# A change to a kernel

A Trainium2 kernel in raw Bass. Each change is traced through the code before it is run; then its result is given, and at the end why.

## The inputs

From the reference program:

~~~python
kernel_name = 'mk_xattn_ffn_d2_seqx_r4_e7d21c'
~~~

The reference program's inputs, by name, type and shape:

~~~text
x: float32 [4, 1024, 256]
ctx_1024: float32 [4, 154, 256]
mask_Bx1x1xS2_ik0: int32 [4, 1, 1, 154]
L0_xattn_W: float32 [256, 512]
L0_xattn_b: float32 [256]
L0_ffn_Wg: float32 [8, 256]
L0_ffn_W1: float32 [8, 512, 256]
L0_ffn_W2: float32 [8, 256, 512]
L0_ffn_W3: float32 [8, 512, 256]
L1_xattn_W_out: float32 [256, 256]
L1_ffn_w_gate: float32 [768, 256]
L1_ffn_w_up: float32 [768, 256]
L1_ffn_w_down: float32 [256, 768]
~~~

## The kernel

This version passes the check below. Parts that the changes do not touch are left out, as marked.

~~~python
from contextlib import ExitStack
import numpy as np
import concourse.bass as bass
from concourse import mybir
F32 = mybir.dt.float32
F32R = mybir.dt.float32r
BF16 = mybir.dt.bfloat16
I32 = mybir.dt.int32
U32 = mybir.dt.uint32
I16 = mybir.dt.int16
U16 = mybir.dt.uint16
ALU = mybir.AluOpType
ACT = mybir.ActivationFunctionType
AX = mybir.AxisListType
P = 128
B, L, D = 4, 1024, 256
N = B * L
NT = N // P
BT = L // P
DC = D // P
S2 = 154
SR = S2 - P
E, CAP, H = 8, 512, 512
HC = H // P
CT = CAP // P
SEG = P // E
ROW = D + E
HEADS, HD = 16, 16
# ... lines 29 to 32 left out
EPS = 1e-5
STEP = 4
NS = NT // STEP
# ... lines 36 to 38 left out
FW = 2 * TB
UP = (NS - 1, NS - 2) + tuple(range(NS - 2))
KEPT = NS - 2
# ... lines 42 to 66 stand in the diff
    return c, digits
def attention_layouts(ctx, mask):
    heads = ctx.reshape(B, S2, HEADS, HD)
# ... lines 70 to 80 left out
    mcol = np.zeros((P, B, 2), np.int32)
# ... lines 82 to 86 left out
    sel = np.zeros((P, 2), np.float32)
# ... lines 88 to 91 left out
class Chain:
    def __init__(self, eng, sem):
        self.eng, self.sem, self.n = eng, sem, 0
    def step(self, ins):
        ins.then_inc(self.sem, 1)
        self.n += 1
    def wait(self):
        self.eng.wait_ge(self.sem, self.n)
    def link(self, ins):
        self.step(ins)
        self.wait()
def skewed(eng, n, ahead, behind):
# ... lines 104 to 112 left out
def skewed2(eng, n, ahead, behind):
# ... lines 114 to 129 left out
        for j in range(k):
            body(i * k + j, j)
def paired(eng, n, body):
# ... lines 133 to 138 stand in the diff
    ch.step(dve.tensor_tensor(tmp, stats[:, :, 1], stats[:, :, 4], ALU.subtract))
    ch.link(dve.tensor_tensor(var, stats[:, :, 2], stats[:, :, 5], ALU.add))
    ch.step(dve.tensor_scalar(var, var, 1.0 / D, EPS, ALU.mult, ALU.add))
    ch.link(dve.tensor_tensor(tmp, tmp, tmp, ALU.mult))
    ch.link(dve.scalar_tensor_tensor(var, tmp, 0.25, var, ALU.mult, ALU.add))
def norm_rstd(dve, ch, root, var, rstd, tmp):
    ch.link(dve.reciprocal(rstd, root))
    ch.link(dve.tensor_tensor(tmp, rstd, rstd, ALU.mult))
    ch.link(dve.tensor_tensor(tmp, tmp, var, ALU.mult))
    ch.link(dve.tensor_scalar(tmp, tmp, -0.5, 1.5, ALU.mult, ALU.add))
    ch.link(dve.tensor_tensor(rstd, rstd, tmp, ALU.mult))
# ... lines 150 to 152 left out
    for _ in range(3):
# ... lines 154 to 156 left out
def build(nc, a, out):
    with ExitStack() as ctx:
        def sem(name):
            return ctx.enter_context(nc.semaphore(name))
        def sb(stack, name, shape, dt=F32):
            return stack.enter_context(nc.sbuf_tensor(name, shape, dt))
        bank = [ctx.enter_context(nc.psum_tensor(f"bank{i}", [P, 1024], F32)) for i in range(4)]
        x3_dram = nc.dram_tensor("x3_dram", (N, D), F32, kind="Internal").ap()
        x2_dram = nc.dram_tensor("x2_dram", (N, D), F32, kind="Internal").ap()
        xs_dram = nc.dram_tensor("xs_dram", (KEPT, P, 2 * DC * STEP * P), F32R, kind="Internal").ap()
        p_dram = nc.dram_tensor("p_dram", (SPILL, P, 2 * STEP * P), F32, kind="Internal").ap()
        row_dram = nc.dram_tensor("row_dram", (N, ROW), F32, kind="Internal").ap()
        def tiles(dram):
            return dram.rearrange("(t p) d -> p t d", p=P)
        cst = sb(ctx, "cst", [P, C_END])
        ident = cst[:, C_ID:C_ID + P]
        ones = cst[:, C_ONE:C_ONE + P]
        stats = sb(ctx, "stats", [P, NT, 6])
        mean = sb(ctx, "mean", [P, NT])
        rstd = sb(ctx, "rstd", [P, NT])
        var = sb(ctx, "var", [P, NT])
        root = sb(ctx, "root", [P, NT])
        tmp = sb(ctx, "tmp", [P, NT])
        idx = sb(ctx, "idx", [P, E, CT], U32)
# ... lines 181 to 186 left out
        xr = sb(ctx, "xr", [P, NT, D])
        resid = ctx.enter_context(ExitStack())
        PR, G, GH, MW, SW = HEADS // 2, 4, 4, 32, 64
        NKB, NKH = GH, 6
        K0, Kr0 = sb(resid, "K0", [P, PR, 2, P], F32R), sb(resid, "Kr0", [P, G, 2, P], F32R)
        Kb0 = sb(resid, "Kb0", [P, G, GH, S2], BF16)
        kbm, any16 = sb(resid, "kbm", [P, B, S2]), sb(resid, "any16", [P, B])
        bic, sel = sb(resid, "bic", [P, B, 2]), sb(resid, "sel", [P, 2])
        identb, identr = sb(resid, "identb", [P, P], BF16), sb(resid, "identr", [P, P], F32R)
        k_in, k_set, k_kb, k_hi, k_lo, w_in = (sem("key_" + n) for n in "in set kb hi lo w".split())
        g_mask, g_mk = sem("g_mask"), sem("g_mk")
        def key_loads(eng, raw, b):
            eng.dma_start(raw[0][:], a["kx"][b]).then_inc(k_in, 16)
            eng.dma_start(raw[1][:], a["kb"][b]).then_inc(k_in, 16)
# ... lines 201 to 204 left out
        def masked_keys(dve, raw, Kb, b):
            dve.wait_ge(k_in, 32 * (b + 1))
            for j in range(GH):
                rows = slice(j * MW, (j + 1) * MW)
                dve.tensor_tensor(Kb[rows, :, j, :], raw[1][rows], kbm[rows, b:b + 1, :].broadcast_to([MW, G, S2]), ALU.mult).then_inc(k_kb, 1)
        def key_heads(act, raw, K, Kr, b, h):
            rows = slice(h * SW, (h + 1) * SW)
            act.wait_ge(k_in, 32 * (b + 1))
            act.activation(K[rows, :, h, :], raw[0][rows, :, 0:P], ACT.Copy, scale=any16[rows, b:b + 1]).then_inc(k_hi, 1)
            for o in range(2):
                act.activation(key_tail(Kr, rows, h, o), raw_tail(raw[0], rows, o), ACT.Copy, scale=any16[rows, b:b + 1]).then_inc(k_hi, 1)
        def key_remainders(dve, raw, K, Kr, b, h):
            rows = slice(h * SW + 32, h * SW + 48)
            dve.wait_ge(k_hi, NKH * b + 3 * h + 3)
            dve.scalar_tensor_tensor(K[rows, :, h, :], raw[0][rows, :, 0:P], any16[rows, b:b + 1], K[rows, :, h, :].bitcast(F32),
                                     ALU.mult, ALU.subtract).then_inc(k_lo, 1)
            for o in range(2):
                dve.scalar_tensor_tensor(key_tail(Kr, rows, h, o), raw_tail(raw[0], rows, o), any16[rows, b:b + 1],
# ... lines 223 to 458 stand in the diff
        f_w, f_dve = sem("f_w"), sem("f_dve")
        WE = DC * H
        flat = xr[:].rearrange("p t d -> p (t d)")
        w = [flat[:, i * 3 * WE:(i + 1) * 3 * WE].rearrange("p (m w) -> p m w", m=3) for i in range(2)]
        h = flat[:, 6 * WE:6 * WE + HC * CAP].rearrange("p (c t) -> p c t", c=HC)
        e_w = [sem(f"e_w{i}") for i in range(2)]
        def expert_weights(eng, e, i):
            for m, name in enumerate(("w1T", "w3T", "w2T")):
                eng.dma_start(w[i][:, m, :].rearrange("p (c h) -> p c h", c=HC if m == 2 else DC),
                              a[name][bass.ds(e, 1)].rearrange("o (c p) h -> p (o c) h", p=P)).then_inc(e_w[i], 16)
        with ExitStack() as st:
            digits = sb(st, "digits", [P, 3 * DIGITS + 1], I32)
            above = [sb(st, f"above{j}", [P, 2 * P]) for j in range(3)]
# ... lines 472 to 478 stand in the diff
            slot, wt = sb(st, "slot", [P, 2 * P]), sb(st, "wt", [P, 2 * P])
            pick = sb(st, "pick", [P, 2 * P])
            small = sb(st, "small", [P, 32])
            sums = sb(st, "sums", [P, 2])
            thr = sb(st, "thr", [P, 1], I32)
            emax = sb(st, "emax", [1, E])
# ... lines 485 to 489 left out
            hot_lo = sb(st, "hot_lo", [P, 2, 16, 2 * P], BF16)
            wT = sb(st, "wT", [P, NT, E])
# ... lines 492 to 527 stand in the diff
                    ch.link(dve.tensor_scalar(sgn, bank[1][:, 0:1], CAP - 0.5, None, ALU.is_lt))
                    ch.link(dve.tensor_scalar(want, sgn, float(N - 2 * CAP + 1), float(CAP), ALU.mult, ALU.add))
                    ch.link(dve.tensor_scalar(sgn, sgn, -2.0, 1.0, ALU.mult, ALU.add))
# ... lines 531 to 533 left out
                    def narrowed(n, pattern, unit, tests):
                        dve.tensor_tensor(cand[:, 0:tests], thr[:].broadcast_to([P, tests]), pattern, ALU.bitwise_or).then_inc(d_tot, 1)
                        dve.wait_ge(d_tot, n * 4 + 1)
# ... lines 537 to 540 left out
                        dve.tensor_scalar(got[:, 0:tests], bank[1][:, 0:tests], want, 0.0, ALU.is_ge, ALU.add,
                                          accum_out=cnt).then_inc(d_tot, 1)
                        dve.wait_ge(d_tot, n * 4 + 2)
                        dve.tensor_tensor(cnt.bitcast(I32), cnt, unit, ALU.mult).then_inc(d_tot, 1)
                        dve.wait_ge(d_tot, n * 4 + 3)
                        dve.tensor_tensor(thr[:], thr[:], cnt.bitcast(I32), ALU.bitwise_or).then_inc(d_tot, 1)
                        dve.wait_ge(d_tot, n * 4 + 4)
                    with dve.Fori(0, DIGITS, 1) as n:
                        narrowed(n, digits[:, bass.ds(n * 3, 3)], cst[:, bass.ds(n * 2 + C_BITS + 1, 1)], 3)
                    narrowed(DIGITS, digits[:, 3 * DIGITS:], cst[:, C_BITS + 30:C_BITS + 31], 1)
                    ch.link(dve.tensor_tensor(star, sgn, thr[:, 0:1].bitcast(F32), ALU.mult))
# ... lines 552 to 558 stand in the diff
                    ch.step(dve.tensor_tensor_reduce(junk[:, 0:E], maxb[:], cst[:, C_IND:C_IND + E], -1.0, 0.0,
                                                     ALU.mult, ALU.add, accum_out=negmax))
# ... lines 561 to 590 left out
                    ch.wait()
                    ch.link(dve.tensor_scalar(hot_lo[:, 0], hot_lo[:, 1], cst[:, C_ROW:C_ROW + 1], None, ALU.mult))
# ... lines 593 to 600 stand in the diff
                    dve.scalar_tensor_tensor(idx32[:], tok[:, :, 1, :], float(P),
                                             junk[0:32, 0:P].rearrange("p (e l) -> p e l", e=E), ALU.mult,
# ... lines 603 to 610 stand in the diff
                    def halves(dst, src):
                        for k in range(2):
# ... lines 613 to 625 left out
                    pe.matmul(bank[3][:, 2:4], blk, sums[:], start=True, stop=True).then_inc(d_pe, 1)
# ... lines 627 to 631 left out
                    halves(bank[2], wt).then_inc(d_pe, 1)
                    pe.wait_ge(d_cnt, CB + 7)
# ... lines 634 to 640 stand in the diff
                    mm.then_inc(d_pe, 1)
        l0.close()
        with ExitStack() as st:
# ... lines 644 to 677 left out
            K = [K0, sb(st, "K1", [P, PR, 2, P], F32R)]
# ... lines 679 to 724 left out
            TURN = {use: (n % 2, n // 2) for n, use in enumerate(TB_USES)}
# ... lines 726 to 832 left out
                def added(s):
                    i, n = TURN["wo", s, 0]
                    x = xr[:, s * QT:(s + 1) * QT, :]
                    dve.wait_ge(full[i], n + 1)
                    dve.tensor_tensor(x, x, pair[i][:].rearrange("p (k d) -> p k d", k=QT), ALU.add).then_inc(done[i], 1)
# ... lines 838 to 904 left out
                def turned(s, f):
                    if s < NQ:
                        i, n = TURN["qt", s, f]
                        act.wait_ge(full[i], n + 1)
                        if s >= 2:
                            act.wait_ge(s_full, (s - 1) * UNITS)
                        act.copy(qT[s % 2][:, 2 * f:2 * f + 2, :, :].rearrange("p n k t -> p (n k t)"), pair[i][:]).then_inc(done[i], 1)
# ... lines 912 to 1150 left out
                xnT = sb(first, "xnT", [P, NS, FW])
# ... lines 1152 to 1361 left out
                def added(i):
                    dve.wait_ge(m_t, (i + 1) * PAIRS)
                    dve.wait_ge(m_x[i % 2], 16 * (i // 2) + 16)
                    if i >= 2:
                        dve.wait_ge(m_out[i % 2], 16 * (i // 2))
                    dve.scalar_tensor_tensor(y[i % 2], bank[i % 2][:], qs[:, 2:3], x3[i % 2][:], ALU.mult, ALU.add).then_inc(m_y, 1)
# ... lines 1368 to 1709 left out
    def turned(w):
        return np.ascontiguousarray(np.swapaxes(np.asarray(w), -1, -2))
    cst, digits = constants()
# ... lines 1713 to 1732 left out
~~~

## The check

Each version is built for the chip and then run in the instruction-level simulator with its race detector on. The run must end, and the outputs must be finite and agree with the reference within bounds. A version can fail by a data race, a semaphore race, a deadlock, NaN or inf, wrong values, a read of memory that it has not written, or a refusal by the build. The simulator fills memory that was never written with NaN and refuses most reads of bytes that still belong to an earlier tile.

## Change 1, to the kernel above

~~~diff
--- before.py
+++ after.py
@@ -42,25 +42,24 @@
 SPILL = 6
 DOWN = (5, 7, 6, 2, 3, 4, 0, 1)
 QMAX = 32767.0
-C_ID, C_BLK, C_TRI = 0, P, 2 * P
-C_IND = 3 * P
+C_ID, C_ONE, C_BLK, C_TRI = 0, P, 2 * P, 3 * P
+C_IND = 4 * P
 C_BITS = C_IND + E
 C_ROW = C_BITS + 31
 C_TILE = C_ROW + 1
-C_ONE = C_TILE + 2 * P
-C_END = C_ONE + P
+C_END = C_TILE + 2 * P
 def constants():
     p = np.arange(P)
     c = np.zeros((P, C_END), np.float32)
-    same = p[:, None] // SEG == p[None, :] // SEG
+    expert, pair = p % E, 4 * (p // E % 4) + p // 32
+    same = expert[:, None] == expert[None, :]
     c[:, C_ID:C_ID + P] = np.eye(P)
     c[:, C_BLK:C_BLK + P] = same
-    c[:, C_TRI:C_TRI + P] = same & (p[:, None] < p[None, :])
-    c[:, C_IND:C_IND + E] = p[:, None] // SEG == np.arange(E)
+    c[:, C_TRI:C_TRI + P] = same & (pair[:, None] < pair[None, :])
+    c[:, C_IND:C_IND + E] = expert[:, None] == np.arange(E)
     c[:, C_BITS:C_BITS + 31] = 2.0 ** np.arange(30, -1, -1)
     c[:, C_ROW] = p
-    k, e, j = np.meshgrid(np.arange(2), np.arange(E), np.arange(SEG), indexing="ij")
-    c[:, C_TILE:C_TILE + 2 * P] = (2 * j + k).reshape(-1)
+    c[:, C_TILE:C_TILE + 2 * P] = (2 * pair + np.arange(2)[:, None]).reshape(-1)
     c[:, C_ONE:C_ONE + P] = 1.0
     digit = (np.arange(1, 4) << (29 - 2 * np.arange(DIGITS)[:, None])).reshape(-1)
     digits = np.broadcast_to(np.append(digit, 1).astype(np.int32), (P, 3 * DIGITS + 1)).copy()
@@ -133,6 +132,17 @@
     with eng.Fori(0, n // 2, 1) as i:
         body(i * 2, 0)
         body(i * 2 + 1, 1)
+def row_variance(dve, ch, stats, var, tmp):
+    ch.step(dve.tensor_tensor(tmp, stats[:, :, 1], stats[:, :, 4], ALU.subtract))
+    ch.link(dve.tensor_tensor(var, stats[:, :, 2], stats[:, :, 5], ALU.add))
+    ch.step(dve.scalar_tensor_tensor(tmp, tmp, 0.25, tmp, ALU.mult, ALU.mult))
+    ch.link(dve.tensor_scalar(var, var, 1.0 / D, EPS, ALU.mult, ALU.add))
+    ch.link(dve.tensor_tensor(var, var, tmp, ALU.add))
+def row_rstd(dve, ch, root, var, rstd, tmp):
+    ch.link(dve.reciprocal(rstd, root))
+    ch.link(dve.scalar_tensor_tensor(tmp, rstd, -0.5, rstd, ALU.mult, ALU.mult))
+    ch.link(dve.tensor_tensor(tmp, tmp, var, ALU.mult))
+    ch.link(dve.scalar_tensor_tensor(rstd, tmp, 1.5, rstd, ALU.add, ALU.mult))
 def norm_variance(dve, ch, stats, mean, var, tmp):
     ch.link(dve.tensor_tensor(mean, stats[:, :, 1], stats[:, :, 4], ALU.add))
     ch.step(dve.tensor_scalar(mean, mean, 0.5, None, ALU.mult))
@@ -223,236 +233,261 @@
                                          key_tail(Kr, rows, h, o).bitcast(F32), ALU.mult, ALU.subtract).then_inc(k_lo, 1)
         x1 = sb(resid, "x1", [P, NT, D])
         l0 = ctx.enter_context(ExitStack())
-        wgT = sb(l0, "wgT", [P, DC, E])
-        wx1T = sb(l0, "wx1T", [P, DC, D])
+        UT = 2
+        NU = NT // UT
+        HS = S2 // 2
         xn = [sb(l0, f"xn{i}", [P, STEP, D]) for i in range(2)]
-        xnT = [sb(l0, f"xnT{i}", [P, STEP, DC, P]) for i in range(2)]
-        scores = sb(l0, "scores", [E, N])
-        bias = sb(l0, "bias", [P, B, D])
+        sg = sb(l0, "sg", [P, 2 * P])
+        shift = sb(l0, "shift", [P, NT])
+        raw0 = sb(l0, "kraw0", [P, PR, S2]), sb(l0, "kbraw0", [P, G, S2])
+        mrow, mcol = sb(l0, "mrow", [P, B, S2], I32), sb(l0, "mcol", [P, B, 2], I32)
+        va, anyv, anyb = sb(l0, "va", [P, B, S2]), sb(l0, "anyv", [P, B]), sb(l0, "anyb", [P, B])
+        x1_out = sem("x1_out")
         with ExitStack() as st:
-            wx2T = sb(st, "wx2T", [P, DC, D])
-            b_bc = sb(st, "b_bc", [P, D])
-            ctx_lo = sb(st, "ctx_lo", [P, B, D])
-            ctx_hi = sb(st, "ctx_hi", [SR, B, D])
-            csum = sb(st, "csum", [P, B, DC, P])
-            raw0 = sb(st, "kraw0", [P, PR, S2]), sb(st, "kbraw0", [P, G, S2])
-            mrow, mcol = sb(st, "mrow", [P, B, S2], I32), sb(st, "mcol", [P, B, 2], I32)
-            va, anyv, anyb = sb(st, "va", [P, B, S2]), sb(st, "anyv", [P, B]), sb(st, "anyb", [P, B])
-            x_in = [sem(f"x_in{b}") for b in range(B)]
-            cst_in, ctx_in, wx_in = sem("cst_in"), sem("ctx_in"), sem("wx_in")
-            a_dve, x_stat, x_root = sem("a_dve"), sem("x_stat"), sem("x_root")
-            csum_done, csum_bc, bias_done, bias_bc = sem("csum_done"), sem("csum_bc"), sem("bias_done"), sem("bias_bc")
+            wgT = sb(st, "wgT", [P, DC, E])
+            wx1T, wx2T = sb(st, "wx1T", [P, DC, D]), sb(st, "wx2T", [P, DC, D])
+            wgz = sb(st, "wgz", [P, DC, 56])
+            b_bc, bias = sb(st, "b_bc", [P, D]), sb(st, "bias", [P, B, D])
+            ctxh = sb(st, "ctxh", [HS, B, 2, D])
+            csum = sb(st, "csum", [P, B * DC])
+            xT = [sb(st, f"xT{i}", [P, STEP, DC, P]) for i in range(2)]
+            x1T = [sb(st, f"x1T{i}", [P, STEP, DC, P]) for i in range(2)]
+            rx, rs = sb(st, "rx", [P, 2, P]), sb(st, "rs", [P, 2 * P])
+            product = [bank[2][:, 0:512], bank[2][:, 512:1024], bank[3][:, 0:512]]
+            raw_sg = bank[3][:, 512:768]
+            early = bank[3][:, 512:1024]
+            x_parts = [(0, STEP), (STEP, BT)] + [(b * BT, (b + 1) * BT) for b in range(1, B)]
+            x_in = [sem(f"x_in{n}") for n in range(B + 1)]
+            id_in, w1_in, ctx_in, w2_in, rest_in = (sem(n + "_in") for n in "id w1 ctx w2 rest".split())
+            s_dve, s_once, s_sums, s_copy, s_bias, s_xb = (sem("s_" + n) for n in "dve once sums copy bias xb".split())
+            s_x, s_var, s_root, s_t1, s_xT, s_mm, s_x1, s_st, s_t2, s_x1T, s_sc = (
+                sem("s_" + n) for n in "x var root t1 xT mm x1 st t2 x1T sc".split())
+            ONCE_CTX, ONCE_W, ONCE_RX = 1, 1 + 2 * DC, 3 + 2 * DC
+            SUM_COL, SUM_CTX, SUM_BIAS, SUM_RSTD = 1, 2, 3, 3 + B
+            COPY_CTX, COPY_RSTD = 1, 2
+            def part_of(s):
+                return s if s < 2 else s // 2 + 1
             with nc.Block() as block:
                 @block.sync
                 def _(sp):
-                    sp.dma_start(cst[:], a["cst"]).then_inc(cst_in, 16)
+                    sp.dma_start(cst[:, 0:2 * P], a["cst"][:, 0:2 * P]).then_inc(id_in, 16)
+                    for n, (t0, t1) in enumerate(x_parts):
+                        sp.dma_start(xr[:, t0:t1, :], tiles(a["x"])[:, t0:t1, :]).then_inc(x_in[n], 16)
+                    sp.dma_start(cst[:, 2 * P:C_END], a["cst"][:, 2 * P:C_END]).then_inc(rest_in, 16)
+                    sp.dma_start(mrow[:], a["mask"].rearrange("(o b) s -> o b s", o=1).broadcast_to([P, B, S2])).then_inc(g_mk, 16)
+                    sp.dma_start(mcol[:], a["mcol"]).then_inc(g_mk, 16)
+                    sp.dma_start(sel[:], a["sel"]).then_inc(g_mk, 16)
+                    key_loads(sp, raw0, 0)
                     for b in range(B):
-                        sp.dma_start(xr[:, b * BT:(b + 1) * BT, :],
-                                     tiles(a["x"])[:, b * BT:(b + 1) * BT, :]).then_inc(x_in[b], 16)
+                        t = slice(b * BT, (b + 1) * BT)
+                        sp.wait_ge(s_x1, (b + 1) * BT)
+                        sp.dma_start(tiles(x2_dram)[:, t, :], x1[:, t, :]).then_inc(x1_out, 16)
+                    sp.wait_ge(rest_in, 16)
                 @block.scalar
                 def _(act):
-                    act.dma_start(mrow[:], a["mask"].rearrange("(o b) s -> o b s", o=1).broadcast_to([P, B, S2])).then_inc(g_mk, 16)
-                    act.dma_start(mcol[:], a["mcol"]).then_inc(g_mk, 16)
-                    act.dma_start(sel[:], a["sel"]).then_inc(g_mk, 16)
-                    act.dma_start(ctx_lo[:], a["ctx"][:, 0:P, :].rearrange("b s d -> s b d")).then_inc(ctx_in, 16)
-                    act.dma_start(ctx_hi[:], a["ctx"][:, P:S2, :].rearrange("b s d -> s b d")).then_inc(ctx_in, 16)
-                    act.dma_start(wx2T[:], a["wx2T"].rearrange("(c p) e -> p c e", p=P)).then_inc(wx_in, 16)
-                    act.dma_start(b_bc[:], a["b"].rearrange("(o d) -> o d", o=1).broadcast_to([P, D])).then_inc(wx_in, 16)
-                    key_loads(act, raw0, 0)
-                    act.dma_start(wx1T[:], a["wx1T"].rearrange("(c p) e -> p c e", p=P)).then_inc(wx_in, 16)
-                    act.dma_start(wgT[:], a["wgT"].rearrange("(c p) e -> p c e", p=P)).then_inc(wx_in, 16)
-                    act.wait_ge(k_set, 3)
-                    act.wait_ge(g_mask, 8)
-                    for h in range(2):
-                        key_heads(act, raw0, K0, Kr0, 0, h)
-                    act.wait_ge(x_stat, NT + 1)
-                    act.activation(root[:], var[:], ACT.Sqrt).then_inc(x_root, 1)
-                    act.wait_ge(wx_in, 64)
+                    act.dma_start(wx1T[:], a["wx1T"].rearrange("(c p) e -> p c e", p=P)).then_inc(w1_in, 16)
+                    act.dma_start(wgT[:], a["wgT"].rearrange("(c p) e -> p c e", p=P)).then_inc(w1_in, 16)
+                    act.dma_start(ctxh[:].rearrange("s b h d -> s (b h) d"), a["ctx"].rearrange("b (h s) d -> s (b h) d", s=HS)).then_inc(ctx_in, 16)
+                    act.dma_start(wx2T[:], a["wx2T"].rearrange("(c p) e -> p c e", p=P)).then_inc(w2_in, 16)
+                    act.dma_start(b_bc[:], a["b"].rearrange("(o d) -> o d", o=1).broadcast_to([P, D])).then_inc(w2_in, 16)
+                    act.preload_act_table(ACT.Sqrt)
+                    def rooted(b):
+                        t = slice(b * BT, (b + 1) * BT) if b < B else slice(0, NT)
+                        act.wait_ge(s_var, b + 1)
+                        act.activation(root[:, t], var[:, t], ACT.Sqrt).then_inc(s_root, 1)
+                    def x_turned(s):
+                        act.wait_ge(s_t1, s + 1)
+                        if s >= 2:
+                            act.wait_ge(s_mm, 2 * (s - 1))
+                        act.copy(xT[s % 2][:].rearrange("p k c t -> p (k c t)"), bank[0][:, :]).then_inc(s_xT, 1)
+                    def x1_turned(s):
+                        act.wait_ge(s_t2, s + 1)
+                        if s >= 2:
+                            act.wait_ge(s_sc, s - 1)
+                        act.copy(x1T[s % 2][:].rearrange("p k c t -> p (k c t)"), bank[1][:, :]).then_inc(s_x1T, 1)
+                    act.wait_ge(s_sums, SUM_CTX)
+                    act.activation(csum[:], early[:, 256 + E:256 + E + B * DC], ACT.Copy, scale=1.0 / S2).then_inc(s_copy, 1)
+                    x_turned(0)
+                    rooted(0)
+                    x_turned(1)
+                    for s in range(1, NS):
+                        x1_turned(s - 1)
+                        if s % 2 == 1 and s < NS - 1:
+                            rooted(s // 2 + 1)
+                        if s + 1 < NS:
+                            x_turned(s + 1)
+                    x1_turned(NS - 1)
+                    rooted(B)
+                    act.wait_ge(s_sums, SUM_RSTD)
+                    act.copy(rs[:], bank[2][:, 0:2 * P]).then_inc(s_copy, 1)
                 @block.vector
                 def _(dve):
-                    ch = Chain(dve, a_dve)
-                    cm = Chain(dve, g_mask)
-                    dve.wait_ge(g_mk, 48)
-                    cm.step(dve.tensor_scalar(bic[:], mcol[:], 0.0, None, ALU.not_equal))
-                    cm.link(dve.tensor_scalar(va[:], mrow[:], 0.0, None, ALU.not_equal))
-                    cm.link(dve.tensor_reduce(anyv[:], va[:], AX.X, ALU.max))
-                    cm.step(dve.tensor_scalar(any16[:], anyv[:], 1.0 / 16, None, ALU.mult))
-                    cm.step(dve.tensor_tensor(bic[:], bic[:], anyv[:].unsqueeze(2).broadcast_to([P, B, 2]), ALU.subtract))
-                    cm.link(dve.tensor_scalar(anyb[:], anyv[:], sel[:, 1:2], None, ALU.mult))
-                    cm.step(dve.tensor_scalar(bic[:], bic[:], 1e20, None, ALU.mult))
-                    cm.step(dve.tensor_scalar(kbm[:], va[:], sel[:, 0:1], None, ALU.mult))
-                    cm.wait()
-                    for b in range(B):
-                        cm.step(dve.tensor_scalar(kbm[:, b, :], kbm[:, b, :], anyb[:, b:b + 1], None, ALU.subtract))
-                    dve.wait_ge(cst_in, 16)
-                    cm.step(dve.tensor_copy(identb[:], ident))
-                    cm.step(dve.tensor_copy(identr[:], ident))
-                    def batch_stats(b):
-                        dve.wait_ge(x_in[b], 16)
-                        for t in range(b * BT, (b + 1) * BT):
-                            dve.bn_stats(stats[:, t, :], xr[:, t, :]).then_inc(x_stat, 1)
-                    batch_stats(0)
-                    batch_stats(1)
-                    dve.wait_ge(csum_done, 1)
-                    for i in range(B * DC):
-                        dve.tensor_scalar(csum[:, i // DC, i % DC, :], ones, bank[0][:, i:i + 1], 1.0 / S2,
-                                          ALU.mult, ALU.mult).then_inc(csum_bc, 1)
-                    batch_stats(2)
-                    cm.wait()
-                    dve.wait_ge(k_set, 3)
-                    masked_keys(dve, raw0, Kb0, 0)
-                    for h in range(2):
-                        key_remainders(dve, raw0, K0, Kr0, 0, h)
-                    batch_stats(3)
-                    dve.wait_ge(bias_done, 1)
-                    dve.wait_ge(wx_in, 64)
-                    for b in range(B):
-                        dve.tensor_tensor(bias[:, b, :], bank[1 + b // 2][:, (b % 2) * 512:(b % 2) * 512 + D], b_bc[:],
-                                          ALU.add).then_inc(bias_bc, 1)
-                    dve.wait_ge(x_stat, NT)
-                    norm_variance(dve, ch, stats, mean[:], var[:], tmp[:])
-                    dve.engine_nop().then_inc(x_stat, 1)
-                    dve.wait_ge(x_root, 1)
-                    norm_rstd(dve, ch, root[:], var[:], rstd[:], tmp[:])
+                    ch = Chain(dve, s_dve)
+                    def x_stats(tiles_):
+                        for t in tiles_:
+                            dve.bn_stats(stats[:, t, :], xr[:, t, :]).then_inc(s_x, 1)
+                    def batch_rstd(b):
+                        t = slice(b * BT, (b + 1) * BT)
+                        dve.wait_ge(s_x, (b + 1) * BT)
+                        row_variance(dve, ch, stats[:, t, :], var[:, t], tmp[:, t])
+                        dve.engine_nop().then_inc(s_var, 1)
+                        dve.wait_ge(s_root, b + 1)
+                        row_rstd(dve, ch, root[:, t], var[:, t], rstd[:, t], tmp[:, t])
+                    def bias_sum(b):
+                        dve.wait_ge(s_sums, SUM_BIAS + b)
+                        dve.tensor_tensor(bias[:, b, :], bank[1][:, b * D:(b + 1) * D], b_bc[:], ALU.add).then_inc(s_bias, 1)
+                    def added(u):
+                        dve.wait_ge(s_mm, u + 1)
+                        dve.wait_ge(s_xb, u // 2 + 1)
+                        for k in range(UT):
+                            t = u * UT + k
+                            dve.scalar_tensor_tensor(x1[:, t, :], product[u % 3][:, k * D:(k + 1) * D], rstd[:, t:t + 1], x1[:, t, :],
+                                                     ALU.mult, ALU.add).then_inc(s_x1, 1)
+                    def x1_stats(u):
+                        dve.wait_ge(s_x1, UT * (u + 1))
+                        for t in range(u * UT, (u + 1) * UT):
+                            dve.bn_stats(stats[:, t, :], x1[:, t, :]).then_inc(s_st, 1)
+                    ch.step(dve.memset(wgz[:], 0.0))
+                    dve.wait_ge(ctx_in, 16)
+                    dve.tensor_tensor(ctxh[:, :, 0, :], ctxh[:, :, 0, :], ctxh[:, :, 1, :], ALU.add).then_inc(s_once, 1)
+                    ch.wait()
+                    dve.wait_ge(s_sums, SUM_COL)
+                    for c in range(DC):
+                        dve.scalar_tensor_tensor(wx1T[:, c, :], early[:, 0:D], -1.0 / D, wx1T[:, c, :], ALU.mult, ALU.add).then_inc(s_once, 1)
+                        dve.scalar_tensor_tensor(wgz[:, c, 24:32], early[:, D:D + E], -1.0 / D, wgT[:, c, :], ALU.mult, ALU.add).then_inc(s_once, 1)
+                    dve.wait_ge(x_in[0], 16)
+                    x_stats(range(0, BT // 2))
+                    dve.wait_ge(x_in[1], 16)
+                    x_stats(range(BT // 2, BT))
+                    dve.wait_ge(w2_in, 32)
+                    bias_sum(0)
+                    batch_rstd(0)
+                    for b in range(1, B):
+                        bias_sum(b)
+                    for u in range(NU):
+                        added(u)
+                        if u >= 1:
+                            x1_stats(u - 1)
+                        b, r = u // 4 + 1, u % 4
+                        if b < B and r in (1, 2):
+                            dve.wait_ge(x_in[b + 1], 16)
+                            x_stats(range(b * BT + (r - 1) * 4, b * BT + r * 4))
+                        if b < B and r == 3:
+                            batch_rstd(b)
+                    x1_stats(NU - 1)
+                    dve.wait_ge(s_st, NT)
+                    row_variance(dve, ch, stats, var[:], tmp[:])
+                    dve.engine_nop().then_inc(s_var, 1)
+                    ch.link(dve.tensor_tensor(mean[:], stats[:, :, 1], stats[:, :, 4], ALU.add))
+                    dve.wait_ge(s_root, B + 1)
+                    row_rstd(dve, ch, root[:], var[:], rstd[:], tmp[:])
+                    for k in range(2):
+                        dve.tensor_copy(rx[:, k, :].rearrange("p (g i e) -> p g i e", g=4, e=E),
+                                        rstd[:].rearrange("p (i g k) -> p k g i", g=4, k=2)[:, k].unsqueeze(3).broadcast_to([P, 4, 4, E])
+                                        ).then_inc(s_once, 1)
+                    ch.step(dve.scalar_tensor_tensor(shift[:], mean[:], -0.5, rstd[:], ALU.mult, ALU.mult))
+                    dve.wait_ge(s_sc, NS)
+                    dve.wait_ge(s_copy, COPY_RSTD)
+                    ch.link(dve.tensor_tensor(sg[:], raw_sg, rs[:], ALU.mult))
                 @block.gpsimd
                 def _(pool):
                     for t in (K0, Kr0, Kb0):
                         pool.memset(t[:].bitcast(F32) if t.dtype == F32R else t[:], 0.0).then_inc(k_set, 1)
+                    for s in range(NS):
+                        t = slice(s * STEP, (s + 1) * STEP)
+                        b = s * STEP // BT
+                        pool.wait_ge(x_in[part_of(s)], 16)
+                        pool.wait_ge(s_bias, b + 1)
+                        pool.tensor_tensor(x1[:, t, :], xr[:, t, :], bias[:, b:b + 1, :].broadcast_to([P, STEP, D]),
+                                           ALU.add).then_inc(s_xb, 1)
                 @block.tensor
                 def _(pe):
-                    pe.wait_ge(cst_in, 16)
-                    pe.wait_ge(ctx_in, 32)
+                    def x_turn(s):
+                        pe.wait_ge(x_in[part_of(s)], 16)
+                        if s >= 1:
+                            pe.wait_ge(s_xT, s)
+                        for k in range(STEP):
+                            for c in range(DC):
+                                mm = pe.transpose(bank[0][:, (k * DC + c) * P:(k * DC + c + 1) * P],
+                                                  xr[:, s * STEP + k, c * P:(c + 1) * P], ident)
+                        mm.then_inc(s_t1, 1)
+                    def times_w1(u):
+                        pe.wait_ge(s_xT, u // 2 + 1)
+                        if u >= 3:
+                            pe.wait_ge(s_x1, UT * (u - 2))
+                        for k in range(UT):
+                            for c in range(DC):
+                                mm = pe.matmul(product[u % 3][:, k * D:(k + 1) * D], xT[u // 2 % 2][:, u % 2 * UT + k, c, :], wx1T[:, c, :],
+                                               start=(c == 0), stop=(c == DC - 1))
+                        mm.then_inc(s_mm, 1)
+                    def x1_turn(s):
+                        pe.wait_ge(s_x1, STEP * (s + 1))
+                        if s >= 1:
+                            pe.wait_ge(s_x1T, s)
+                        for k in range(STEP):
+                            for c in range(DC):
+                                mm = pe.transpose(bank[1][:, (k * DC + c) * P:(k * DC + c + 1) * P],
+                                                  x1[:, s * STEP + k, c * P:(c + 1) * P], ident)
+                        mm.then_inc(s_t2, 1)
+                    def scored(s):
+                        pe.wait_ge(s_x1T, s + 1)
+                        for c in range(DC):
+                            for q in range(2):
+                                i, g = (2 * s + q) // 4, (2 * s + q) % 4
+                                mm = pe.matmul(raw_sg[g * 32:(g + 1) * 32, :], wgz[:, c, 24 - 8 * i:56 - 8 * i],
+                                               x1T[s % 2][:, 2 * q:2 * q + 2, c, :], start=(i == 0 and c == 0),
+                                               stop=(i == 3 and c == DC - 1), skip_group_check=True)
+                        mm.then_inc(s_sc, 1)
+                    def biased(b):
+                        for c in range(DC):
+                            i = b * DC + c
+                            mm = pe.matmul(bank[1][:, b * D:(b + 1) * D], csum[:, i:i + 1].broadcast_to([P, P]), wx2T[:, c, :],
+                                           start=(c == 0), stop=(c == DC - 1))
+                        mm.then_inc(s_sums, 1)
+                    pe.wait_ge(id_in, 16)
+                    pe.wait_ge(w1_in, 32)
+                    for c in range(DC):
+                        pe.matmul(early[:, 0:D], ones, wx1T[:, c, :], start=(c == 0), stop=(c == DC - 1))
+                    for c in range(DC):
+                        mm = pe.matmul(early[:, D:D + E], ones, wgT[:, c, :], start=(c == 0), stop=(c == DC - 1))
+                    mm.then_inc(s_sums, 1)
+                    pe.wait_ge(s_once, ONCE_CTX)
                     for b in range(B):
                         for c in range(DC):
-                            i = b * DC + c
-                            pe.matmul(bank[0][:, i:i + 1], ctx_lo[:, b, c * P:(c + 1) * P], ones[:, 0:1],
-                                      start=True, stop=False)
-                            mm = pe.matmul(bank[0][:, i:i + 1], ctx_hi[:, b, c * P:(c + 1) * P], ones[0:SR, 0:1],
-                                           start=False, stop=True)
-                    mm.then_inc(csum_done, 1)
-                    pe.wait_ge(csum_bc, B * DC)
-                    pe.wait_ge(wx_in, 64)
-                    for b in range(B):
-                        for c in range(DC):
-                            mm = pe.matmul(bank[1 + b // 2][:, (b % 2) * 512:(b % 2) * 512 + D], csum[:, b, c, :],
-                                           wx2T[:, c, :], start=(c == 0), stop=(c == DC - 1))
-                    mm.then_inc(bias_done, 1)
-        b_xn, b_t, b_xnT, b_mm, b_x1, b_st = (sem(n) for n in ("b_xn", "b_t", "b_xnT", "b_mm", "b_x1", "b_st"))
-        b_dve, b_root, b_var, b_pre = sem("b_dve"), sem("b_root"), sem("b_var"), sem("b_pre")
-        with nc.Block() as block:
-            @block.vector
-            def _(dve):
-                ch = Chain(dve, b_dve)
-                def normed(s, i):
-                    dve.wait_ge(b_t, s + 1)
-                    for k in range(STEP):
-                        dve.tensor_scalar(xn[i][:, k, :], xr[:, s * STEP + k, :], mean[:, bass.ds(s * STEP + k, 1)],
-                                          rstd[:, bass.ds(s * STEP + k, 1)], ALU.subtract, ALU.mult).then_inc(b_xn, 1)
-                def added(s, i):
-                    dve.wait_ge(b_mm, s + 1)
-                    dve.wait_ge(b_pre, s + 1)
-                    dve.tensor_tensor(x1[:, bass.ds(s * STEP, STEP), :], x1[:, bass.ds(s * STEP, STEP), :],
-                                      bank[2 + i][:, :].rearrange("p (k d) -> p k d", k=STEP), ALU.add).then_inc(b_x1, 1)
-                    dve.wait_ge(b_x1, s + 3)
-                    for k in range(STEP):
-                        dve.bn_stats(stats[:, s * STEP + k, :], x1[:, s * STEP + k, :]).then_inc(b_st, 1)
-                dve.sem_inc(b_x1, 2)
-                skewed2(dve, NS, normed, added)
-                dve.wait_ge(b_st, NT)
-                norm_variance(dve, ch, stats, mean[:], var[:], tmp[:])
-                dve.engine_nop().then_inc(b_var, 1)
-                dve.wait_ge(b_root, 1)
-                norm_rstd(dve, ch, root[:], var[:], rstd[:], tmp[:])
-            @block.tensor
-            def _(pe):
-                pe.sem_inc(b_t, 2)
-                def turned(s, i):
-                    pe.wait_ge(b_xn, s * STEP + STEP)
-                    pe.wait_ge(b_xnT, s + 1)
-                    for k in range(STEP):
-                        for c in range(DC):
-                            mm = pe.transpose(bank[i][:, (k * DC + c) * P:(k * DC + c + 1) * P],
-                                              xn[i][:, k, c * P:(c + 1) * P], ident)
-                    mm.then_inc(b_t, 1)
-                def product(s, i):
-                    pe.wait_ge(b_xnT, s + 3)
-                    pe.wait_ge(b_x1, s + 1)
-                    for k in range(STEP):
-                        for c in range(DC):
-                            mm = pe.matmul(bank[2 + i][:, k * D:(k + 1) * D], xnT[i][:, k, c, :], wx1T[:, c, :],
-                                           start=(c == 0), stop=(c == DC - 1))
-                    mm.then_inc(b_mm, 1)
-                skewed(pe, NS, turned, product)
-            @block.scalar
-            def _(act):
-                act.sem_inc(b_xnT, 2)
-                def copied(s, i):
-                    act.wait_ge(b_t, s + 3)
-                    act.copy(xnT[i][:].rearrange("p k c t -> p (k c t)"), bank[i][:, :]).then_inc(b_xnT, 1)
-                act.preload_act_table(ACT.Sqrt)
-                paired(act, NS, copied)
-                act.wait_ge(b_var, 1)
-                act.activation(root[:], var[:], ACT.Sqrt).then_inc(b_root, 1)
-            @block.gpsimd
-            def _(pool):
-                for s in range(NS):
-                    t = slice(s * STEP, (s + 1) * STEP)
-                    b = s * STEP // BT
-                    pool.tensor_tensor(x1[:, t, :], xr[:, t, :], bias[:, b:b + 1, :].broadcast_to([P, STEP, D]),
-                                       ALU.add).then_inc(b_pre, 1)
-        c_xn, c_t, c_xnT, c_mm, c_sc = (sem(n) for n in ("c_xn", "c_t", "c_xnT", "c_mm", "c_sc"))
-        c_row = [sem(f"c_row{i}") for i in range(2)]
-        with nc.Block() as block:
-            @block.vector
-            def _(dve):
-                def normed(s, i):
-                    dve.wait_ge(c_t, s + 1)
-                    dve.wait_ge(c_row[i], s * 8 + (16 - 8 * i))
-                    for k in range(STEP):
-                        dve.tensor_scalar(xn[i][:, k, :], x1[:, s * STEP + k, :], mean[:, bass.ds(s * STEP + k, 1)],
-                                          rstd[:, bass.ds(s * STEP + k, 1)], ALU.subtract, ALU.mult).then_inc(c_xn, 1)
-                def kept(s, i):
-                    dve.wait_ge(c_mm, s + 1)
-                    dve.tensor_copy(scores[:, bass.ds(s * STEP * P, STEP * P)], bank[2 + i][0:E, 0:STEP * P]).then_inc(c_sc, 1)
-                dve.sem_inc(c_sc, 2)
-                skewed2(dve, NS, normed, kept)
-            @block.sync
-            def _(sp):
-                for i in range(2):
-                    sp.sem_inc(c_row[i], 16)
-                def written(s, i):
-                    sp.wait_ge(c_xn, s * STEP + STEP)
-                    sp.dma_start(tiles(row_dram)[:, bass.ds(s * STEP, STEP), 0:D], xn[i][:]).then_inc(c_row[i], 16)
-                paired(sp, NS, written)
-                for i in range(2):
-                    sp.wait_ge(c_row[i], 16 + 16 * (NS // 2))
-            @block.tensor
-            def _(pe):
-                pe.sem_inc(c_t, 2)
-                def turned(s, i):
-                    pe.wait_ge(c_xn, s * STEP + STEP)
-                    pe.wait_ge(c_xnT, s + 1)
-                    for k in range(STEP):
-                        for c in range(DC):
-                            mm = pe.transpose(bank[i][:, (k * DC + c) * P:(k * DC + c + 1) * P],
-                                              xn[i][:, k, c * P:(c + 1) * P], ident)
-                    mm.then_inc(c_t, 1)
-                def product(s, i):
-                    pe.wait_ge(c_xnT, s + 3)
-                    pe.wait_ge(c_sc, s + 1)
-                    for c in range(DC):
-                        mm = pe.matmul(bank[2 + i][0:E, 0:STEP * P], wgT[:, c, :], xnT[i][:, :, c, :],
-                                       start=(c == 0), stop=(c == DC - 1))
-                    mm.then_inc(c_mm, 1)
-                skewed(pe, NS, turned, product)
-            @block.scalar
-            def _(act):
-                act.sem_inc(c_xnT, 2)
-                def copied(s, i):
-                    act.wait_ge(c_t, s + 3)
-                    act.copy(xnT[i][:].rearrange("p k c t -> p (k c t)"), bank[i][:, :]).then_inc(c_xnT, 1)
-                act.preload_act_table(ACT.Exp)
-                paired(act, NS, copied)
+                            i = D + E + b * DC + c
+                            mm = pe.matmul(early[:, i:i + 1], ctxh[:, b, 0, c * P:(c + 1) * P], ones[0:HS, 0:1], start=True, stop=True)
+                    mm.then_inc(s_sums, 1)
+                    x_turn(0)
+                    pe.wait_ge(s_copy, COPY_CTX)
+                    pe.wait_ge(w2_in, 32)
+                    biased(0)
+                    biased(1)
+                    pe.wait_ge(s_once, ONCE_W)
+                    times_w1(0)
+                    x_turn(1)
+                    biased(2)
+                    times_w1(1)
+                    biased(3)
+                    times_w1(2)
+                    pe.wait_ge(s_bias, B)
+                    x1_turn(0)
+                    x_turn(2)
+                    times_w1(3)
+                    scored(0)
+                    for s in range(2, NS):
+                        times_w1(2 * s)
+                        x1_turn(s - 1)
+                        if s + 1 < NS:
+                            x_turn(s + 1)
+                        times_w1(2 * s + 1)
+                        scored(s - 1)
+                    x1_turn(NS - 1)
+                    scored(NS - 1)
+                    pe.wait_ge(s_x1, NT)
+                    pe.wait_ge(s_once, ONCE_RX)
+                    for k in range(2):
+                        mm = pe.transpose(bank[2][:, k * P:(k + 1) * P], rx[:, k, :], ident)
+                    mm.then_inc(s_sums, 1)
         NW = 2 * HIC * D + DC * HI
         wn = x1[:].rearrange("p t d -> p (t d)")[:, 0:NW]
         wblk = wn.rearrange("p (n q) -> p n q", q=QB)
@@ -472,7 +507,6 @@
             cand = sb(st, "cand", [P, 3], I32)
             cnt3 = sb(st, "cnt3", [P, 3])
             got = sb(st, "got", [P, 3])
-            sg = sb(st, "sg", [P, 2 * P])
             v = sb(st, "v", [P, 2 * P])
             junk = sb(st, "junk", [P, 2 * P])
             gt, eq, cgt, ceq = (sb(st, n, [P, 2 * P]) for n in ("gt", "eq", "cgt", "ceq"))
@@ -492,36 +526,37 @@
             idx32 = sb(st, "idx32", [32, E, 16], U32)
             sgn, cnt0, want, cnt, rowmax, negmax, star, need, sume, rsum = (small[:, i:i + 1] for i in range(10))
             d_dve, d_cnt, d_pe, d_act, d_bits, d_out = (sem(n) for n in ("d_dve", "d_cnt", "d_pe", "d_act", "d_bits", "d_out"))
-            d_tot, d_wt, d_idx, d_x1, d_sg = (sem("d_" + n) for n in "tot wt idx x1 sg".split())
+            d_tot, d_wt, d_idx, d_row = (sem("d_" + n) for n in "tot wt idx row".split())
+            d_put = [sem(f"d_put{i}") for i in range(2)]
             NB = DIGITS + 1
             CB = 3 * DIGITS + 1
             onesw = ones[:, 0:1].broadcast_to([P, 2 * P])
             with nc.Block() as block:
                 @block.sync
                 def _(sp):
-                    sp.dma_start(sg[:], scores[:].rearrange("e (j t) -> e j t", j=SEG)).then_inc(d_sg, 16)
                     sp.dma_start(digits[:], a["digits"]).then_inc(d_bits, 16)
-                    for b in range(B):
-                        t = slice(b * BT, (b + 1) * BT)
-                        sp.dma_start(tiles(x2_dram)[:, t, :], x1[:, t, :]).then_inc(d_x1, 16)
                     for i in range(2):
                         expert_weights(sp, i, i)
-                    sp.wait_ge(d_x1, 16 * B)
+                    for s in range(NS):
+                        sp.wait_ge(d_row, s * STEP + STEP)
+                        sp.dma_start(tiles(row_dram)[:, s * STEP:(s + 1) * STEP, 0:D], xn[s % 2][:]).then_inc(d_put[s % 2], 16)
+                    sp.wait_ge(x1_out, 16 * B)
                     at = 0
                     for name, n, cols in (("w_up", HIC, D), ("w_gate", HIC, D), ("w_down", DC, HI)):
                         sp.dma_start(wn[:, at:at + n * cols].rearrange("p (n w) -> p n w", n=n),
                                       a[name].rearrange("(n p) w -> p n w", p=P)).then_inc(f_w, 16)
                         at += n * cols
-                    sp.wait_ge(d_wt, 1)
+                    sp.wait_ge(d_wt, 2)
                     sp.dma_start(tiles(row_dram)[:, :, D:ROW], wT[:]).then_inc(d_out, 16)
                     sp.wait_ge(d_idx, 1)
                     for g in range(CT):
                         sp.dma_start(idx[32 * g:32 * g + 32, :, :], idx32[:, :, CT * g:CT * g + CT]).then_inc(d_out, 16)
                     sp.wait_ge(d_out, 16 * (1 + CT))
+                    for i in range(2):
+                        sp.wait_ge(d_put[i], 16 * (NS // 2))
                 @block.vector
                 def _(dve):
                     ch = Chain(dve, d_dve)
-                    dve.wait_ge(d_sg, 16)
                     ch.link(dve.tensor_reduce(rowmax, sg[:], AX.X, ALU.max))
                     dve.tensor_scalar(junk[:], sg[:], 0.0, 0.0, ALU.is_ge, ALU.add, accum_out=cnt0).then_inc(d_cnt, 1)
                     dve.wait_ge(d_pe, 1)
@@ -552,7 +587,7 @@
                     ch.step(dve.tensor_scalar(gt[:], sg[:], star, 0.0, ALU.is_gt, ALU.add, accum_out=sums[:, 0:1]))
                     dve.tensor_scalar(eq[:], sg[:], star, 0.0, ALU.is_equal, ALU.add, accum_out=sums[:, 1:2]).then_inc(d_cnt, 1)
                     dve.wait_ge(d_pe, NB + 2)
-                    dve.tensor_reduce(emax[:], bank[2][0:1, 0:P].rearrange("o (e j) -> o e j", e=E), AX.X,
+                    dve.tensor_reduce(emax[:], bank[2][0:1, 0:P].rearrange("o (u e) -> o e u", e=E), AX.X,
                                       ALU.max).then_inc(d_cnt, 1)
                     dve.wait_ge(d_pe, NB + 3)
                     ch.link(dve.tensor_copy(maxb[:], bank[2][:, 512:512 + E]))
@@ -593,8 +628,28 @@
                     ch.link(dve.tensor_tensor(hot_lo[:, 1], hot_lo[:, 1], tile16[:].unsqueeze(1).broadcast_to([P, 16, 2 * P]), ALU.mult))
                     dve.engine_nop().then_inc(d_cnt, 1)
                     dve.wait_ge(d_pe, NB + 7)
-                    dve.tensor_copy(wT[:].rearrange("p (j k) e -> p k e j", k=2),
-                                    bank[2][:, 0:2 * P].rearrange("p (k e j) -> p k e j", k=2, e=E)).then_inc(d_wt, 1)
+                    for k in range(2):
+                        dve.tensor_copy(wT[:].rearrange("p (i g k) e -> p k g i e", k=2, g=4)[:, k],
+                                        bank[2][:, k * P:(k + 1) * P].rearrange("p (g i e) -> p g i e", g=4, e=E)).then_inc(d_wt, 1)
+                    cm = Chain(dve, g_mask)
+                    dve.wait_ge(g_mk, 48)
+                    cm.step(dve.tensor_scalar(bic[:], mcol[:], 0.0, None, ALU.not_equal))
+                    cm.link(dve.tensor_scalar(va[:], mrow[:], 0.0, None, ALU.not_equal))
+                    cm.link(dve.tensor_reduce(anyv[:], va[:], AX.X, ALU.max))
+                    cm.step(dve.tensor_scalar(any16[:], anyv[:], 1.0 / 16, None, ALU.mult))
+                    cm.step(dve.tensor_tensor(bic[:], bic[:], anyv[:].unsqueeze(2).broadcast_to([P, B, 2]), ALU.subtract))
+                    cm.link(dve.tensor_scalar(anyb[:], anyv[:], sel[:, 1:2], None, ALU.mult))
+                    cm.step(dve.tensor_scalar(bic[:], bic[:], 1e20, None, ALU.mult))
+                    cm.step(dve.tensor_scalar(kbm[:], va[:], sel[:, 0:1], None, ALU.mult))
+                    cm.wait()
+                    for b in range(B):
+                        cm.step(dve.tensor_scalar(kbm[:, b, :], kbm[:, b, :], anyb[:, b:b + 1], None, ALU.subtract))
+                    cm.step(dve.tensor_copy(identb[:], ident))
+                    cm.link(dve.tensor_copy(identr[:], ident))
+                    dve.wait_ge(k_set, 3)
+                    masked_keys(dve, raw0, Kb0, 0)
+                    for h in range(2):
+                        key_remainders(dve, raw0, K0, Kr0, 0, h)
                     dve.wait_ge(d_pe, NB + 8)
                     tok = bank[3][0:32, 512:512 + E * 32].rearrange("p (e n l) -> p e n l", e=E, n=2)
                     ch.link(dve.tensor_copy(junk[0:32, 0:P].rearrange("p (e l) -> p e l", e=E), tok[:, :, 0, :]))
@@ -603,8 +658,20 @@
                                              ALU.add).then_inc(d_idx, 1)
                 @block.scalar
                 def _(act):
+                    for s in range(NS):
+                        if s >= 2:
+                            act.wait_ge(d_put[s % 2], 16 * (s // 2))
+                        for k in range(STEP):
+                            t = s * STEP + k
+                            act.activation(xn[s % 2][:, k, :], x1[:, t, :], ACT.Identity, bias=shift[:, t:t + 1],
+                                           scale=rstd[:, t:t + 1]).then_inc(d_row, 1)
+                    act.preload_act_table(ACT.Exp)
                     act.wait_ge(d_dve, 10)
                     act.activation(v[:], sg[:], ACT.Exp, bias=negmax).then_inc(d_act, 1)
+                    act.wait_ge(k_set, 3)
+                    act.wait_ge(g_mask, 8)
+                    for h in range(2):
+                        key_heads(act, raw0, K0, Kr0, 0, h)
                 @block.tensor
                 def _(pe):
                     blk, tri = cst[:, C_BLK:C_BLK + P], cst[:, C_TRI:C_TRI + P]
@@ -634,7 +701,7 @@
                     for e in range(E):
                         for k in range(2):
                             for j in range(SEG):
-                                n = (k * E + e) * SEG + j
+                                n = k * P + j * E + e
                                 mm = pe.matmul(bank[3][0:32, 512 + e * 32:512 + (e + 1) * 32], hot_hi[:, :, n],
                                                hot_lo[:].rearrange("p k l n -> p (k l) n")[:, :, n],
                                                start=(k + j == 0), stop=(k == 1 and j == SEG - 1))
~~~

### Trace

1. Hunks in order.
- Constants: `C_ONE` moves to column 128. `C_BLK`, `C_TRI`, `C_IND` and `C_TILE` are rebuilt for partition p = 32g + 8i + e with pair = 4i + g.
- `row_variance` and `row_rstd` are new.
- Phases A, B and C merge into one block. New buffers: `wgz`, `ctxh`, `xT`, `x1T`, `rx`, `rs`, `shift`. New semaphores include `s_*` and `x1_out`.
- Phase D: `sg` is no longer loaded by DMA, rows are written by ScalarE through `xn`, mask and key work moves here, `d_wt` counts 2, and the emax, wT and one-hot layouts change.

2. Layout. For pair u = 2s+q, `scored` uses i = u//4, g = u%4. The slice `24 - 8*i:56 - 8*i` is 32 wide and puts the gate columns at rows 8i..8i+7: i=0 reads 24:56, i=3 reads 0:32. Output partitions are therefore 32g+8i+e, matching `pair` and `expert`. `C_TILE` column kP+p is 2·pair+k. The one-hot loop takes n = kP + 8j + e, the 16 partitions of expert e. emax `(u e)` and wT `(i g k)` agree. Token order (pair, k, row) is the old order, so `C_TRI` gives the same ranks. Lines 561-590, 613-625 and 627-631 are left out.

3. Accumulation. Could a start in `raw_sg` wipe another group? A start clears one bank over the quadrants written. Each g is its own quadrant, and its only start is i=0, c=0: s=0 for g=0,1 and s=1 for g=2,3. The last addition is i=3, c=1 in s=6,7. The zero columns of `wgz` add 0; its memset is followed by `ch.wait()` before columns 24:32 are written. Product 2 is columns 0:512, another bank.

4. Folded centering. `early[:, 0:D]` is the column sum of wx1T, and wx1T − sum/D gives (x−mean)W. The in-place update waits for `SUM_COL`=1, attached to the last wgT matmul, and matmuls complete in order. `s_once` runs 1, 5 (`ONCE_W`), 7 (`ONCE_RX`); `s_sums` runs 1, 2, 3..6, 7 (`SUM_RSTD`). Each has one incrementing engine. Newton: −0.5r²·var+1.5, times r, equals the old form. `shift` is −0.5·(sum of half means)·rstd, as required.

5. First trips for deadlock. ScalarE: csum, x_turned(0), `rooted(0)` needs s_var 1. VectorE reaches that after bias_sum(0), which needs PE biased(0), which needs s_copy 1: already given. PE times_w1(2) needs s_xT 2, after rooted(0). PE `wait_ge(s_bias, B)` needs sums 6, given by biased(3) before it. x1_turn(0) needs s_x1 4: added(0) and added(1) need s_mm 2 and s_xb 1.

6. Middle trip, ScalarE s=1: x1_turned(0), then rooted(1) needs s_var 2, given at u=3 after added(3), needing s_mm 4. PE issues times_w1(3) before `scored(0)`, so it arrives. At s=3 rooted(2) needs added(7), s_mm 8: times_w1(7) needs s_xT 4 and s_x1 10, and is issued before scored(2). Last trip: x1_turned(7) needs s_sc 6; rooted(B) needs s_var 5; the rx transposes need s_once 7 and then give s_sums 7. No cycle.

7. Reuse. xT[s%2] waits `2*(s-1)` products: s=2 needs 2, s=7 needs 12, exactly the last readers. x1T waits s−1 scored. product[u%3] waits `UT*(u-2)`: u=3 waits 2, u=15 waits 26, tiles through 25, which is added(12). bank[2] is rewritten after s_x1 32. `raw_sg` starts after `ONCE_W` and `COPY_CTX`, so both readers of `early` have finished.

8. Stats. x1_stats(u−1) overwrites tiles of a batch only after its rstd: tiles 8,9 at u=5, batch_rstd(1) at u=3. The final `row_variance` waits s_st 32. Batch parts: x_parts has five ranges, part_of gives 0,1,2,2,3,3,4,4, and VectorE waits x_in[b+1].

9. Same PSUM bank, different bytes. After s_sums 1, PE writes `early` columns 264..271 once s_once is 1, while VectorE reads columns 0:264 of that bank. ScalarE reads 264:272 beside it. PE biased(1) writes bank[1] 256:512 while `bias_sum(0)` reads 0:256. Nothing orders these pairs. The Trainium skill's "PSUM — Partial Sum Buffer" says two engines on one bank and quadrant at once collide on hardware, disjoint columns included. By bytes every pair is disjoint and each read waits for its own writer. The fault appears only if the detector works by bank, which the printed lines do not settle. This stays open as the main risk.

10. Correction of scope for bank[1]: x1_turn(0) overwrites bias columns only after `pe.wait_ge(s_bias, B)`. No byte overlap is left there.

11. Phase D. xn[s%2] waits d_put 16·(s//2) and SP ends with 64 on each. The f_w DMAs overwrite x1 after SP has passed d_row 32 and x1_out 64, so ScalarE reads and x2_dram writes are done. Expert weights overwrite xr after the merged block. `d_dve` 10 still names negmax, since the removed line was only a wait. g_mask 8 covers any16 (the 4th). key_heads wait k_in 32; VectorE's k_hi waits are met because ScalarE needs nothing later from VectorE. `sg` is finished by `ch.link`. raw0, mrow and va live in l0, closed after this block.

12. Operands and space. ctxh has 77 partitions, with `ones[0:HS]` matching. Each new VectorE instruction has at most one PSUM tensor; Pool touches SBUF only. Stationary `csum` broadcast is fp32 [128,128]. Output starts are 0/32/64/96. l0 falls from about 38 KiB to 22; the inner stack grows to about 36, a smaller sum than before.

13. Forecast. Waits, counts, layout and lifetimes hold. Rounding changes in the scores could swap a token near the threshold, but this is unlikely. The riskiest access is PE writing `early` or bank[1] beside a reader of the same bank. By bytes it is closed by the disjoint columns and the `SUM_*` waits; by bank it would be a race. A pass is the likelier outcome, with a PSUM bank conflict as the alternative.

Verdict before the run: it passes the check (chance of passing: 64 in 100).

### Result

The version failed with a data race.

~~~text
PsumBankConflict: PSUM bank conflict (core 0): PE WRITE(bank3) and the earlier DVE READ(bank3) both use PSUM bank 7, partitions 0-31, and nothing orders them: the earlier instruction is DVE instruction #6 and engine PE is only synchronized with DVE instructions through #2.
Prior Instruction I-149 : DVE TensorScalarPtr out=[dt.float32@wgz_set+80:[[112, 128], [1, 8]]] in=[dt.float32@bank3_set+768:[[1024, 128], [1, 8]], -0.00390625, dt.float32@wgT_set+8:[[16, 128], [1, 8]]] op0=AluOpType.mult reverse0=False op1=AluOpType.add reverse1=False apply_transpose=False is_tensor_scalar_addr=False is_scalar_tensor_tensor=True is_tensor_tensor_scan=False negate_second_output=False  update:S[s_once]++1
Current Instruction I-453 :  PE Matmult wait:S[s_once]>=1 out=[dt.float32@bank3_set+776:[[1024, 128], [1, 1]]] in=[dt.float32@cst_set+128:[[808, 77], [1, 1]], dt.float32@ctxh_set:[[2048, 77], [1, 128]]] start_tensor_calc=True stop_tensor_calc=True tile_size=(128, 128) tile_position=(0, 0) 
~~~

## Trying a fix

Step 9 found it: I-453, PE writing `early` column 264 (bank3+776) after `s_once` 1, meets DVE read #6, I-149, in PSUM bank 7. PE must await `ONCE_W`. Its second pair recurs: `bias_sum(0)` beside `biased(1)`, `bias_sum(2)` beside `biased(3)`; each read must await its bank's second sum.

~~~diff
--- before.py
+++ after.py
@@ -335,5 +335,5 @@
                         row_rstd(dve, ch, root[:, t], var[:, t], rstd[:, t], tmp[:, t])
                     def bias_sum(b):
-                        dve.wait_ge(s_sums, SUM_BIAS + b)
+                        dve.wait_ge(s_sums, SUM_BIAS + b // 2 * 2 + 1)
                         dve.tensor_tensor(bias[:, b, :], bank[1][:, b * D:(b + 1) * D], b_bc[:], ALU.add).then_inc(s_bias, 1)
                     def added(u):
@@ -452,5 +452,5 @@
                         mm = pe.matmul(early[:, D:D + E], ones, wgT[:, c, :], start=(c == 0), stop=(c == DC - 1))
                     mm.then_inc(s_sums, 1)
-                    pe.wait_ge(s_once, ONCE_CTX)
+                    pe.wait_ge(s_once, ONCE_W)
                     for b in range(B):
                         for c in range(DC):
~~~

Count 5 covers all four VectorE reads of `early`; they need only `s_sums` 1, already given. The bias reads wait for 4, 4, 6, 6, and PE reaches `biased(1)` and `biased(3)` without any `s_bias` wait, so no cycle forms. ScalarE's read of `early` is ordered through PE. The remaining risks are a hidden fault in the rebuilt last phase, partly left out, and score rounding near the threshold. Chance of passing: 80 in 100.

The patched version passed the check.

The run confirms that the two longer waits together satisfy the check; neither was tested alone, and the patched version was not run on a chip. The patch cures the fault by order. It gives up the overlap of the context sums with the folds, and of `biased(1)` and `biased(3)` with bias reads. The sums could instead go to `bank[2]`, unused until `times_w1(0)`. "they need only `s_sums` 1" is false: `dve.wait_ge(ctx_in, 16)` also stands before the folds.

## Why change 1 failed

The rule, in the message and in the PSUM page of the Trainium skill, goes by bank and 32-partition quadrant, so disjoint columns give no protection. Before the change the context sums had `bank[0]` and were read only after `csum_done`; the bias reads waited for `bias_done`, given after the last bias product.

A chip would be harmed when the accesses coincide: the skill gives `PSUM_COLLISION`, status 1004 and mostly wrong data for the colliding reader, disjoint columns included. That timing is not run.

The trace in hindsight. Step 9 found the exact pair and cited the bank rule. It then left open whether disjoint bytes might satisfy the check. Nothing more was needed: `ONCE_CTX` = 1 precedes all four folds, so no wait ordered the pair, and the check counts hazards that nothing orders. The removed code also kept each bias row in its own bank, `bank[1 + b // 2][:, (b % 2) * 512:...]`.

Step 13's "Waits, counts, layout and lifetimes hold" is therefore false. Step 10 holds, by bank too, but it concerns `x1_turn(0)` alone, and step 9 left out the pair of `biased(3)` and `bias_sum(2)`. Step 9's ScalarE read beside VectorE's reads of `early` was real as well, since the skill counts read against read. In the patched version all these pairs are ordered. The trace should have ranked the conflict as the likelier outcome and forecast a failure by a race, where step 13 calls a pass likelier.

To carry over. When a change packs several small PSUM results into one 2 KiB bank, check each pair of accesses by different engines by bank and quadrant, reads against reads included, and require semaphores to order them, directly or through another engine, even where the columns are disjoint. Here the wait value must cover the last reader of the bank (`ONCE_W`), not only the producer of the new operand (`ONCE_CTX`).
